# A change to a kernel

A Trainium2 kernel in raw Bass. Each change is traced through the code before it is run; then its result is given, and at the end why.

## The inputs

The reference program's inputs, by name, type and shape:

~~~text
x: float32 [12500, 48]
src: int32 [200000]
dst: int32 [200000]
edge_attr_16: float32 [200000, 16]
edge_attr_32: float32 [200000, 32]
edge_weight1: float32 [200000, 1]
L0_gnn_W1: float32 [128, 128]
L0_gnn_b1: float32 [128]
L0_gnn_W2: float32 [128, 48]
L0_gnn_b2: float32 [48]
L2_gnn_theta_w: float32 [48, 48]
L2_gnn_theta_b: float32 [48]
L2_gnn_phi_w: float32 [48, 48]
L2_gnn_phi_b: float32 [48]
L3_gnn_W1: float32 [112, 128]
L3_gnn_b1: float32 [128]
L3_gnn_W2: float32 [128, 128]
L3_gnn_b2: float32 [128]
L3_gnn_W3: float32 [128, 48]
L3_gnn_b3: float32 [48]
~~~

## The kernel

This version passes the check below. Parts that the changes do not touch are left out, as marked.

~~~python
import concourse.bass as bass
from concourse import mybir
from contextlib import ExitStack
P = 128
D = 48
TJ = 4
CHUNK = P * TJ
CH = 4
GROUP = CH * CHUNK
RING = 2 * CH
NODE_BLOCKS = 7
COUNT_COLS = 32
BIG = 3.0e38
class Chunk:
    def __init__(self, turn, k):
        self.slot = k % RING
        self.turn = turn + k // RING
        self.n = turn * RING + k
        self.half = self.slot // CH
        self.at_group_start = self.slot % CH == 0
        self.fixed = isinstance(self.n, int)
def pipeline(eng, stages, turns, loop_turns=None):
    loop_turns = turns if loop_turns is None else loop_turns
    for k in range(RING):
        for lag, stage in stages:
            if k >= lag:
                stage(Chunk(0, k - lag))
    if loop_turns > 1:
        with eng.Fori(1, loop_turns) as turn:
            for k in range(RING):
                for lag, stage in stages:
                    stage(Chunk(turn, k - lag))
    for turn in range(max(loop_turns, 1), turns):
        for k in range(RING):
            for lag, stage in stages:
                stage(Chunk(turn, k - lag))
    for k in range(max(lag for lag, _ in stages)):
        for lag, stage in stages:
            if k < lag:
                stage(Chunk(turns, k - lag))
def build(nc, x_in, src_in, dst_in, dst_prev_in, ea0_in, ea3_in, w_in,
# ... lines 42 to 44 left out
    ALU = mybir.AluOpType
    ACT = mybir.ActivationFunctionType
    AX = mybir.AxisListType.X
    N = x_in.shape[0]
    B = N // P
    E = dst_in.shape[0]
    EC = E // P
    LO = P
    HI = N // LO
    GROUPS = E // GROUP
    TURNS = GROUPS // 2
    NCH = E // CHUNK
    NQ = B // NODE_BLOCKS
    SPLIT = max(1, TURNS * 7 // 20)
    HID = L0_W1.shape[1]
    ZERO_STEP = next(k for k in (7, 6, 5, 3, 2, 1) if EC // 16 % k == 0)
    assert B % NODE_BLOCKS == 0 and GROUPS % 2 == 0 and NCH % RING == 0
    dram = lambda name, shape, dt: nc.dram_tensor(name, shape, dt, kind="Internal").ap()
    widths = [D, D + 1, D, D]
    table = [dram(f"table{l}", (N, widths[l]), f32) for l in range(4)]
    prefix = [dram(f"prefix{l}", (E, widths[l]), f32) for l in range(4)]
    first_rows = dram("first_rows", (E + N, D), f32)
    spool = dram("spool", (E, D), f32)
    count_dram = dram("count_dram", (2, N), f32)
    same_row = dram("same_row", (E,), bf16)
    restart_row = dram("restart_row", (E,), bf16)
# ... lines 71 to 74 left out
    with ctx:
        def sb(name, shape, dt=f32):
            return ctx.enter_context(nc.sbuf_tensor(name, shape, dt))
        def sem(name):
            return ctx.enter_context(nc.semaphore(name))
# ... lines 80 to 97 left out
        wq = sb("wq", [D, D])
        b1_0 = sb("b1_0", [P, 1])
        b1_3 = sb("b1_3", [P, 1])
        b2_3 = sb("b2_3", [P, 1])
        b2_0 = sb("b2_0", [P, 1, D])
        b3_3 = sb("b3_3", [P, 1, D])
# ... lines 104 to 108 left out
        e_prev = sb("e_prev", [P, EC], i32)
        e_w = sb("e_w", [P, EC])
        e_start = sb("e_start", [P, EC])
        e_max = sb("e_max", [P, EC])
        e_tmp = sb("e_tmp", [P, EC])
        e_half = sb("e_half", [P, EC], bf16)
        e_half2 = sb("e_half2", [P, EC], bf16)
        row_stat = sb("row_stat", [P, 2])
        carry_row = sb("carry_row", [1, 2, P])
        carry_scan = sb("carry_scan", [1, P + 1])
        carry = sb("carry", [P, 1])
        low_ids_i = sb("low_ids_i", [P, LO], i32)
        low_ids = sb("low_ids", [P, LO], bf16)
        high_cols = sb("high_cols", [P, COUNT_COLS])
        low_cols = sb("low_cols", [P, COUNT_COLS])
        high_hot = sb("high_hot", [P, COUNT_COLS, LO], bf16)
        low_hot = sb("low_hot", [P, COUNT_COLS, LO], bf16)
        counts = sb("counts", [HI, 2, LO])
        row_total = sb("row_total", [HI, 1])
        above = sb("above", [P, P])
        node_id_i = sb("node_id_i", [P, B], i32)
        node_id = sb("node_id", [P, B])
        idx = sb("idx", [P, 2, CH * TJ], i32)
        Gs = sb("Gs", [P, RING, TJ * D])
        G = sb("G", [P, RING, TJ, 112])
        K = sb("K", [P, RING, CHUNK])
        H1 = sb("H1", [P, 4, CHUNK])
        H2 = sb("H2", [P, 4, CHUNK])
        S = sb("S", [P, 4, CHUNK])
        O = sb("O", [P, RING, TJ * (D + 1)])
        mask_f = sb("mask_f", [P, 2, GROUP])
        mask_h = mask_f[:, :, :].bitcast(bf16)
        ex = sb("ex", [P, 2, CH, TJ])
        R = sb("R", [P, 2, NODE_BLOCKS, D + 1])
        u = sb("u", [P, 2, NODE_BLOCKS, D])
        u2 = sb("u2", [P, 2, NODE_BLOCKS, D])
        ns = sb("ns", [P, 2, 6, NODE_BLOCKS])
        pT = [ctx.enter_context(nc.psum_tensor(f"pT{i}", [P, CHUNK], f32)) for i in range(2)]
        pH1 = [ctx.enter_context(nc.psum_tensor(f"pH1_{i}", [P, CHUNK], f32)) for i in range(2)]
        pH2 = [ctx.enter_context(nc.psum_tensor(f"pH2_{i}", [P, CHUNK], f32)) for i in range(2)]
        pO = [ctx.enter_context(nc.psum_tensor(f"pO{i}", [P, CHUNK], f32)) for i in range(2)]
# ... lines 150 to 197 left out
        def per_layer(name, layers=(0, 1, 2, 3)):
            return {l: sem(f"{name}{l}") for l in layers}
        def per_half(name, layers):
            return {l: [sem(f"{name}{l}_{i}") for i in range(2)] for l in layers}
        MLP = (0, 3)
# ... lines 203 to 208 left out
        ex_in = per_half("ex_in", (1,))
        gathered = [sem(f"gathered{i}") for i in range(RING)]
        weighted = per_layer("weighted", (1,))
# ... lines 212 to 215 left out
        relu1 = per_layer("relu1_", MLP)
        hidden2 = per_layer("hidden2_", (3,))
        relu2 = per_layer("relu2_", (3,))
        scanned = per_layer("scanned")
# ... lines 220 to 222 left out
        KROWS = {0: 128, 3: 112}
        def column(v):
            return v.rearrange("(h o) -> h o", o=1)
        def on_all(v):
            return v.rearrange("(o d) -> o d", o=1).to_broadcast([P, D])
# ... lines 228 to 238 left out
        ALL_WEIGHTS = 16 * len(weight_loads)
# ... lines 240 to 245 left out
        def _(sp):
# ... lines 247 to 252 left out
            def store_h(v, q):
                sp.wait_ge(h_made[v], q + 1)
                bs = slice(q * NODE_BLOCKS, (q + 1) * NODE_BLOCKS)
                sp.dma_start(table[v].rearrange("(p b) d -> p b d", p=P)[:, bs, :],
                             h[:, bs, 0:widths[v]]).then_inc(h_stored[v], 16)
            for q in range(NQ):
                store_h(0, q)
            def idx_load(turn, half):
                g = turn * 2 + half
                sp.dma_start(idx[:, half, :], src_in[bass.ds(g, 1), :, :].rearrange("o p k -> (o p) k"))\
                  .then_inc(idx_in[half], 16)
            def spool_store(turn, half):
                g = turn * 2 + half
                sp.dma_start(spool_view[bass.ds(g, 1), :, :, :].rearrange("o p c w -> (o p) c w"),
                             Gs[:, half * CH:(half + 1) * CH, :]).then_inc(spool_stored[half], 16)
            def group_gathered(turn, half):
                for s in range(half * CH, (half + 1) * CH):
                    sp.wait_ge(gathered[s], (turn + 1) * (16 * TJ))
                sp.sem_inc(sp_passed, 1)
            idx_load(0, 0)
# ... lines 273 to 287 left out
            for l in range(1, 4):
# ... lines 289 to 292 left out
                def load(turn, half, l=l, ex_view=ex_view):
                    g = turn * 2 + half
                    first_turn = isinstance(turn, int) and turn == 0
                    if not first_turn:
                        for s in range(half * CH, (half + 1) * CH):
                            sp.wait_ge(gathered[s], (l * TURNS + turn) * (16 * TJ))
                        sp.sem_inc(sp_passed, 1)
                    sp.dma_start(idx[:, half, :], src_in[bass.ds(g, 1), :, :].rearrange("o p k -> (o p) k"))\
# ... lines 301 to 315 left out
                    if l == 1:
                        if not first_turn:
                            sp.wait_ge(weighted[l], done)
                            sp.sem_inc(sp_passed, 1)
                        for c in range(CH):
                            sp.dma_start(ex[:, half, c, :],
                                         ex_view[bass.ds(g, 1), :, c, :].rearrange("o p j -> (o p) j"))\
                              .then_inc(ex_in[l][half], 16)
                    if not first_turn:
                        sp.wait_ge(scanned[l], done)
                        sp.sem_inc(sp_passed, 1)
                    rows = P if l in MLP else 64
                    mrow = {1: decay_row, 2: restart_row, 3: same_row}[l]
                    mdst = mask_f[0:rows, half, :] if l == 1 else mask_h[0:rows, half, 0:GROUP]
                    sp.dma_start(mdst, mrow[bass.ds(g * GROUP, GROUP)].rearrange("(o n) -> o n", o=1)
                                 .to_broadcast([rows, GROUP])).then_inc(mask_in[half], 16)
                def store(turn, half, l=l, rows_view=rows_view):
                    g = turn * 2 + half
                    sp.wait_ge(rows_copied[l], turn * RING + (half + 1) * CH)
                    sp.sem_inc(sp_passed, 1)
                    W = TJ * widths[l]
                    sp.dma_start(rows_view[bass.ds(g, 1), :, :, :].rearrange("o p c w -> (o p) c w"),
                                 O[:, half * CH:(half + 1) * CH, 0:W]).then_inc(rows_stored[half], 16)
# ... lines 339 to 355 left out
            for half in range(2):
                sp.wait_ge(rows_stored[half], 16 * TURNS * 4)
            for l in range(4):
                sp.wait_ge(h_stored[l], 16 * NQ)
# ... lines 360 to 362 left out
        def _(pool):
            pool.memset(ident[:, :], 0.0).then_inc(ident_set, 1)
            pool.wait_ge(ident_set, 1)
            pool.affine_select(out=ident[:, :], in_=ident[:, :], compare_op=ALU.not_equal, fill=1.0,
                               base=0, pattern=[[-1, P]], channel_multiplier=1).then_inc(ident_done, 1)
            pool.iota(low_ids_i[:, :], pattern=[[1, LO]], base=0, channel_multiplier=0).then_inc(node_id_set, 1)
            pool.iota(node_id_i[:, :], pattern=[[1, B]], base=0, channel_multiplier=B).then_inc(node_id_set, 1)
            pool.memset(above[:, :], 1.0).then_inc(ident_set, 1)
# ... lines 371 to 374 left out
            def scatter(v, q):
                pool.wait_ge(h_made[v], q + 1)
                for b in range(q * NODE_BLOCKS, (q + 1) * NODE_BLOCKS):
                    pool.indirect_dma_start(first_rows, bass.IndirectOffsetOnAxis(ap=first_edge[:, b:b + 1], axis=0),
                                            h[:, b, 0:D], None).then_inc(h_scattered[v], 16)
            pool.wait_ge(G_zeroed, 1)
            for l in range(4):
                pool.wait_ge(h_stored[l], 16 * NQ)
                def gather(c, l=l):
                    if c.at_group_start:
                        pool.wait_ge(idx_in[c.half], (l * TURNS + c.turn + 1) * 16)
                    if l == 0:
                        if not (c.fixed and c.n < RING) and c.at_group_start:
# ... lines 388 to 391 left out
                    for j in range(TJ):
                        k = (c.slot % CH) * TJ + j
                        rows = Gs[:, c.slot, j * D:(j + 1) * D] if l == 0 else G[:, c.slot, j, 0:widths[l]]
                        pool.indirect_dma_start(rows, None, table[l],
                                                bass.IndirectOffsetOnAxis(ap=idx[:, c.half, k:k + 1], axis=0))\
                            .then_inc(gathered[c.slot], 16)
                if l > 0:
                    pipeline(pool, [(0, gather)], TURNS)
# ... lines 400 to 409 left out
                for half in range(2):
                    pool.wait_ge(rows_stored[half], 16 * TURNS * (l + 1))
                v = l + 1
                for q in range(NQ):
# ... lines 414 to 425 left out
        def _(act):
            def sqrt_var(v, q):
                act.wait_ge(var_made[v], q + 1)
                act.activation(ns[:, q % 2, 2, :], ns[:, q % 2, 1, :], ACT.Sqrt, bias=eps[:, :], scale=1.0 / D)\
                   .then_inc(sd_made[v], 1)
            act.dma_start(e_w[:, :], w_in.rearrange("(p c) -> p c", p=P)).then_inc(w_edge_in, 16)
            for part, data in weight_loads:
                act.dma_start(part, data).then_inc(weights_in, 16)
            for q in range(NQ):
                sqrt_var(0, q)
# ... lines 436 to 446 left out
            act.wait_ge(ends_made, 1)
            act.dma_start(count_dram.rearrange("a (h l) -> h a l", l=LO), counts[:, :, :]).then_inc(ends_stored, 16)
            act.wait_ge(ends_stored, 16)
            act.dma_start(count[:, :], count_dram[0, :].rearrange("(p b) -> p b", p=P)).then_inc(ends_in, 16)
# ... lines 451 to 470 left out
            act.wait_ge(weights_in, ALL_WEIGHTS)
            def load_rows_0(turn, pair):
                half, k = divmod(2 * pair, CH)
                g = turn * 2 + half
                if k == 0:
                    act.wait_ge(spool_stored[half], (turn + 1) * 16)
                    act.sem_inc(act_passed, 1)
                for part, view in ((0, spool_view), (1, first_flat)):
                    act.dma_start(G0[:, 2 * pair:2 * pair + 2, part * TJ * D:(part + 1) * TJ * D],
                                  view[bass.ds(g, 1), :, k:k + 2, :].rearrange("o p c w -> (o p) c w"))\
                       .then_inc(rows_in[pair], 16)
            def load_features_0(turn, half):
                g = turn * 2 + half
                if not (isinstance(turn, int) and turn == 0):
                    done = turn * RING + (half - 1) * CH
                    act.wait_ge(hidden1[0], done)
                    act.wait_ge(scanned[0], done)
                    act.sem_inc(act_passed, 1)
                ks = K[:, half * CH:(half + 1) * CH, :].rearrange("k c n -> k (c n)")
                act.dma_start(ks[48:64, :], ea0_in[0:16, bass.ds(g * GROUP, GROUP)]).then_inc(ea_in[0][half], 16)
                act.dma_start(ks[112:128, :], ea0_in[16:32, bass.ds(g * GROUP, GROUP)]).then_inc(ea_in[0][half], 16)
                act.dma_start(mask_h[:, half, 0:GROUP],
                              same_row[bass.ds(g * GROUP, GROUP)].rearrange("(o n) -> o n", o=1)
                              .to_broadcast([P, GROUP])).then_inc(mask_in[half], 16)
            def next_features_0(c):
                if c.at_group_start and not (c.fixed and c.turn + 1 >= TURNS):
                    load_features_0(c.turn + 1, c.half)
            def next_rows_0(c):
                if c.slot % 2 and not (c.fixed and c.turn + 1 >= TURNS):
                    load_rows_0(c.turn + 1, c.slot // 2)
            def store_rows_0(c):
                if c.slot % CH == CH - 1:
                    act.wait_ge(rows_copied[0], c.n + 1)
                    act.sem_inc(act_passed, 1)
                    g = c.turn * 2 + c.half
                    view = prefix[0].rearrange("(g c p j) d -> g p c (j d)", c=CH, p=P, j=TJ)
                    act.dma_start(view[bass.ds(g, 1), :, :, :].rearrange("o p c w -> (o p) c w"),
                                  O[:, c.half * CH:(c.half + 1) * CH, 0:TJ * D]).then_inc(rows_stored[c.half], 16)
            act.wait_ge(same_stored, 32)
            act.wait_ge(h_scattered[0], 16 * B)
            act.wait_ge(G_zeroed, 1)
            for half in range(2):
                load_features_0(0, half)
            for pair in range(RING // 2):
                load_rows_0(0, pair)
            for l in range(4):
                def copy_src(c, l=l):
                    act.wait_ge(transposed[l], c.n + 1)
                    if not (c.fixed and c.n < RING):
                        act.wait_ge(hidden1[l], c.n - (RING - 1))
                    first = 64 if l == 0 else 0
                    act.activation(K[first:first + D, c.slot, :], pT[c.slot % 2][0:D, :], ACT.Copy).then_inc(src_copied[l], 1)
                def relu_1(c, l=l):
                    act.wait_ge(hidden1[l], c.n + 1)
                    if not (c.fixed and c.n < 4):
                        act.wait_ge(scanned[l] if l == 0 else hidden2[l], c.n - 3)
                    act.activation(H1[:, c.slot % 4, :], pH1[c.slot % 2][:, :], ACT.Relu,
                                   bias=(b1_0 if l == 0 else b1_3)[:, :]).then_inc(relu1[l], 1)
                def relu_2(c, l=l):
                    act.wait_ge(hidden2[l], c.n + 1)
                    if not (c.fixed and c.n < 4):
                        act.wait_ge(scanned[l], c.n - 3)
                    act.activation(H2[:, c.slot % 4, :], pH2[c.slot % 2][:, :], ACT.Relu, bias=b2_3[:, :])\
                       .then_inc(relu2[l], 1)
                def copy_rows(c, l=l):
                    act.wait_ge(rows_made[l], c.n + 1)
                    if c.at_group_start and not (c.fixed and c.n < RING):
                        act.wait_ge(rows_stored[c.half], (l * TURNS + c.turn) * 16)
                    W = TJ * widths[l]
                    act.activation(O[:, c.slot, 0:W], pO[c.slot % 2][:, 0:W], ACT.Copy).then_inc(rows_copied[l], 1)
                stages = {0: [(2, next_rows_0), (6, next_features_0), (0, copy_src), (1, relu_1), (3, copy_rows),
                              (4, store_rows_0)],
                          1: [(3, copy_rows)],
                          2: [(0, copy_src), (3, copy_rows)],
                          3: [(0, copy_src), (1, relu_1), (3, copy_rows), (1, relu_2)]}[l]
                pipeline(act, stages, TURNS, TURNS - 1 if l == 0 else TURNS)
                v = l + 1
                for q in range(NQ):
                    if v == 2:
                        act.wait_ge(elu_arg, q + 1)
                        act.activation(u2[:, q % 2, :, :], u2[:, q % 2, :, :], ACT.Exp).then_inc(elu_exp, 1)
                    if v == 3:
                        for i in range(2):
                            act.wait_ge(hT_made, 2 * q + i + 1)
                            if q:
                                act.wait_ge(theta_h, q)
                            act.activation(K[0:D, i, :], pT[i][0:D, :], ACT.Copy).then_inc(hT_copied, 1)
                    if v < 4:
                        sqrt_var(v, q)
        @block.tensor
        def _(pe):
            def count_edges(k, start, stop):
                last = pe.matmul(pO[0][0:HI, 0:LO], high_hot[:, k, 0:HI], low_hot[:, k, :], start=start, stop=stop)
                if k % HALF == HALF - 1:
                    last.then_inc(hot_counted, 1)
            HALF = COUNT_COLS // 2
            steps = EC // COUNT_COLS
# ... lines 568 to 587 left out
            for l in range(4):
                rows_T = 112 if l in MLP else widths[l]
                def transpose_rows(c, l=l, rows_T=rows_T):
                    if l > 0:
                        pe.wait_ge(gathered[c.slot], (l * TURNS + c.turn + 1) * (16 * TJ))
                    elif c.slot % 2 == 0:
                        pe.wait_ge(rows_in[c.slot // 2], (c.turn + 1) * 32)
                    if l == 3 and c.at_group_start:
                        pe.wait_ge(first_in[l][c.half], (c.turn + 1) * (16 * CH))
                    if l == 1:
                        pe.wait_ge(weighted[l], c.n + 1)
                    if not (c.fixed and c.n < 2):
                        if l in MLP:
                            pe.wait_ge(dst_spread[l], c.n - 1)
                        if l != 1:
                            pe.wait_ge(src_copied[l], c.n - 1)
                        else:
                            pe.wait_ge(scanned[l], c.n - 1)
                    pe.sem_inc(pe_passed, 1)
                    o = pT[c.slot % 2][:, :].rearrange("k (p j) -> k p j", j=TJ)
                    oX = pH2[c.slot % 2][:, :].rearrange("k (p j) -> k p j", j=TJ)
                    for j in range(TJ):
                        if l == 0:
                            pe.transpose(o[0:D, :, j], G0[:, c.slot, j * D:(j + 1) * D], ident[:, :])
                            last = pe.transpose(oX[0:D, :, j], G0[:, c.slot, (TJ + j) * D:(TJ + j + 1) * D],
                                                ident[:, :])
                        else:
                            last = pe.transpose(o[0:rows_T, :, j], G[:, c.slot, j, 0:rows_T], ident[:, :])
                    last.then_inc(transposed[l], 1)
                def layer_1(c, l=l):
                    pe.wait_ge(src_copied[l], c.n + 1)
                    if l in MLP:
                        pe.wait_ge(dst_spread[l], c.n + 1)
                        if c.at_group_start:
                            pe.wait_ge(ea_in[l][c.half], (c.turn + 1) * (32 if l == 0 else 16))
                    if not (c.fixed and c.n < 2):
                        pe.wait_ge(relu1[l] if l in MLP else scanned[l], c.n - 1)
                    if l in MLP:
                        k = KROWS[l]
                        w = w1_0 if l == 0 else w1_3
                        pe.matmul(pH1[c.slot % 2][:, :], w[0:k, :], K[0:k, c.slot, :], start=True, stop=True)\
                          .then_inc(hidden1[l], 1)
                    else:
                        pe.sem_inc(pe_passed, 1)
                        pe.matmul(pH1[c.slot % 2][0:D, :], wq[:, :], K[0:D, c.slot, :], start=True, stop=True)\
                          .then_inc(hidden1[l], 1)
                def layer_2(c, l=l):
                    pe.wait_ge(relu1[l], c.n + 1)
                    if not (c.fixed and c.n < 2):
                        pe.wait_ge(relu2[l], c.n - 1)
                    pe.matmul(pH2[c.slot % 2][:, :], w2_3[:, :], H1[:, c.slot % 4, :], start=True, stop=True)\
                      .then_inc(hidden2[l], 1)
                def make_rows(c, l=l):
                    pe.wait_ge(scanned[l], c.n + 1)
                    if not (c.fixed and c.n < 2):
                        pe.wait_ge(rows_copied[l], c.n - 1)
                    pe.sem_inc(pe_passed, 1)
                    w = widths[l]
                    s = S[:, c.slot % 4, :].rearrange("k (p j) -> k p j", j=TJ)
                    for j in range(TJ):
                        o = pO[c.slot % 2][:, j * w:(j + 1) * w]
                        if l in MLP:
                            last = pe.matmul(o, s[:, :, j], (w2_0 if l == 0 else w3_3)[:, :], start=True, stop=True)
                        else:
                            last = pe.transpose(o, s[0:w, :, j], ident[0:w, 0:w])
                    last.then_inc(rows_made[l], 1)
                if l == 2:
                    pe.wait_ge(wq_made, 1)
                stages = {0: [(0, transpose_rows), (1, layer_1), (3, make_rows)],
                          1: [(0, transpose_rows), (3, make_rows)],
                          2: [(0, transpose_rows), (1, layer_1), (3, make_rows)],
                          3: [(0, transpose_rows), (1, layer_1), (3, make_rows), (1, layer_2)]}[l]
                pipeline(pe, stages, TURNS)
                if l == 2:
                    pe.wait_ge(src_copied[2], NCH)
                    pe.wait_ge(rows_copied[2], NCH)
                    for q in range(NQ):
                        for i in range(2):
# ... lines 666 to 668 left out
                            for k in ks:
                                last = pe.transpose(pT[i][0:D, (k - 4 * i) * P:(k - 4 * i + 1) * P],
                                                    h[:, q * NODE_BLOCKS + k, 0:D], ident[:, :])
                            last.then_inc(hT_made, 1)
                        pe.wait_ge(hT_copied, 2 * q + 2)
                        if q >= 2:
                            pe.wait_ge(last_rows_used[3], q - 1)
                        for k in range(NODE_BLOCKS):
                            last = pe.matmul(pO[q % 2][:, k * D:(k + 1) * D],
                                             K[0:D, k // 4, (k % 4) * P:(k % 4 + 1) * P], thetaT[:, :],
                                             start=True, stop=True)
                        last.then_inc(theta_h, 1)
        @block.vector
        def _(dve):
            own = [0]
            def link(ins):
                own[0] += 1
                ins.then_inc(vector_done, 1)
                dve.wait_ge(vector_done, own[0])
# ... lines 688 to 692 left out
            def over_features(v):
                return v.rearrange("p (b o) -> p b o", o=1).to_broadcast([P, NODE_BLOCKS, D])
            def layernorm(v, q):
                bs = slice(q * NODE_BLOCKS, (q + 1) * NODE_BLOCKS)
                s = q % 2
                link(dve.tensor_reduce(ns[:, s, 0, :], x[:, bs, :], AX, ALU.add))
                link(dve.tensor_scalar(ns[:, s, 0, :], ns[:, s, 0, :], 1.0 / D, None, ALU.mult))
                link(dve.tensor_tensor(u[:, s, :, :], x[:, bs, :], over_features(ns[:, s, 0, :]), ALU.subtract))
                link(dve.tensor_tensor(u2[:, s, :, :], u[:, s, :, :], u[:, s, :, :], ALU.mult))
                dve.tensor_reduce(ns[:, s, 1, :], u2[:, s, :, :], AX, ALU.add).then_inc(var_made[v], 1)
            def finish_norm(v, q):
                bs = slice(q * NODE_BLOCKS, (q + 1) * NODE_BLOCKS)
                s = q % 2
                dve.wait_ge(sd_made[v], q + 1)
                link(dve.reciprocal(ns[:, s, 3, :], ns[:, s, 2, :]))
                dve.scalar_tensor_tensor(h[:, bs, 0:D], u[:, s, :, :], 0.0, over_features(ns[:, s, 3, :]),
                                         ALU.max, ALU.mult).then_inc(h_made[v], 1)
            for q in range(NQ):
                if q < 2:
                    dve.wait_ge(x_loaded[q], 16)
                layernorm(0, q)
                if q:
                    finish_norm(0, q - 1)
            finish_norm(0, NQ - 1)
            dve.wait_ge(edges_in, 32)
            link(dve.tensor_tensor(e_start[:, :], e_dst[:, :], e_prev[:, :], ALU.not_equal))
            dve.tensor_scalar(e_half[:, :], e_start[:, :], -1.0, 1.0, ALU.mult, ALU.add).then_inc(same_made, 1)
            dve.tensor_scalar(e_half2[:, :], e_start[:, :], -BIG, None, ALU.mult).then_inc(same_made, 1)
            shift = LO.bit_length() - 1
            dve.wait_ge(node_id_set, 2)
            link(dve.tensor_copy(low_ids[:, :], low_ids_i[:, :]))
            link(dve.tensor_copy(node_id[:, :], node_id_i[:, :]))
            link(dve.tensor_scalar(e_prev[:, :], e_dst[:, :], shift, None, ALU.arith_shift_right))
            link(dve.tensor_scalar(e_dst[:, :], e_dst[:, :], LO - 1, None, ALU.bitwise_and))
            link(dve.tensor_copy(e_max[:, :], e_prev[:, :]))
            link(dve.tensor_copy(e_tmp[:, :], e_dst[:, :]))
            HALF = COUNT_COLS // 2
            def one_hots(i, fixed):
                for k in range(COUNT_COLS):
                    if k % HALF == 0 and not fixed:
                        dve.wait_ge(hot_counted, i * 2 + (k // HALF - 1))
                        dve.sem_inc(dve_passed, 1)
                    if k == 0:
                        if not fixed:
                            dve.wait_ge(hot_made, i * 2)
                        cols = bass.ds(i * COUNT_COLS, COUNT_COLS)
                        dve.tensor_copy(high_cols[:, :], e_max[:, cols]).then_inc(cols_copied, 1)
                        dve.tensor_copy(low_cols[:, :], e_tmp[:, cols]).then_inc(cols_copied, 1)
                        dve.wait_ge(cols_copied, i * 2 + 2)
                        dve.sem_inc(dve_passed, 1)
                    dve.tensor_scalar(high_hot[:, k, :], low_ids[:, :], high_cols[:, k:k + 1], None, ALU.is_equal)
                    last = dve.tensor_scalar(low_hot[:, k, :], low_ids[:, :], low_cols[:, k:k + 1], None,
                                             ALU.is_equal)
                    if k % HALF == HALF - 1:
                        last.then_inc(hot_made, 1)
            steps = EC // COUNT_COLS
            one_hots(0, True)
            with dve.Fori(1, steps) as i:
                one_hots(i, False)
            dve.wait_ge(hot_counted, 2 * steps)
            link(dve.tensor_copy(counts[:, 0, :], pO[0][0:HI, 0:LO]))
            dve.tensor_reduce(row_total[:, :], counts[:, 0, :], AX, ALU.add).then_inc(totals_made, 1)
            link(dve.memset(high_hot[:, 0, :], 1.0))
            dve.wait_ge(totals_summed, 1)
            link(dve.tensor_copy(row_total[:, :], pO[1][0:HI, 0:1]))
            dve.tensor_tensor_scan(counts[:, 1, :], high_hot[0:HI, 0, :], counts[:, 0, :], row_total[:, :],
                                   ALU.mult, ALU.add).then_inc(ends_made, 1)
            dve.wait_ge(ends_in, 32)
            link(dve.tensor_scalar(filled[:, :], count[:, :], 0.0, None, ALU.is_gt))
            link(dve.tensor_scalar(empty[:, :], filled[:, :], -1.0, 1.0, ALU.mult, ALU.add))
            link(dve.tensor_scalar(last_edge[:, :], end[:, :], -1.0, 0.0, ALU.add, ALU.max))
            link(dve.tensor_scalar(node_tmp[:, :], count[:, :], 1.0, None, ALU.max))
            link(dve.reciprocal(inv_count[:, :], node_tmp[:, :]))
            link(dve.tensor_tensor(end[:, :], end[:, :], count[:, :], ALU.subtract))
            link(dve.tensor_scalar(node_id[:, :], node_id[:, :], float(E), None, ALU.add))
            link(dve.tensor_tensor(end[:, :], end[:, :], node_id[:, :], ALU.subtract))
            link(dve.tensor_tensor(end[:, :], end[:, :], filled[:, :], ALU.mult))
            dve.tensor_tensor(first_edge[:, :], end[:, :], node_id[:, :], ALU.add).then_inc(places_made, 1)
            dve.wait_ge(w_edge_in, 16)
            link(dve.tensor_scalar(e_tmp[:, :], e_start[:, :], -BIG, None, ALU.mult))
            link(dve.tensor_tensor_scan(e_max[:, :], e_tmp[:, :], e_w[:, :], -BIG, ALU.add, ALU.max))
            link(dve.tensor_copy(row_stat[:, 1:2], e_max[:, EC - 1:EC]))
            dve.tensor_reduce(row_stat[:, 0:1], e_tmp[:, :], AX, ALU.min).then_inc(carry_made, 1)
            link(dve.memset(carry_scan[:, 0:1], -BIG))
            dve.wait_ge(carry_hop[1], 16)
            dve.tensor_tensor_scan(carry_scan[:, 1:P + 1], carry_row[:, 0, :], carry_row[:, 1, :], -BIG,
                                   ALU.add, ALU.max).then_inc(carry_made, 1)
            dve.wait_ge(carry_hop[3], 16)
            link(dve.tensor_tensor_scan(e_max[:, :], e_tmp[:, :], e_w[:, :], carry[:, :], ALU.add, ALU.max))
            dve.tensor_tensor(e_tmp[:, :], e_w[:, :], e_max[:, :], ALU.subtract).then_inc(ex_arg_made, 1)
            link(dve.tensor_copy(row_stat[:, 0:1], carry[:, :]))
            dve.wait_ge(ex_made, 1)
            link(dve.tensor_tensor(e_w[:, 1:EC], e_max[:, 0:EC - 1], e_max[:, 1:EC], ALU.subtract))
            link(dve.tensor_tensor(e_w[:, 0:1], carry[:, :], e_max[:, 0:1], ALU.subtract))
            dve.tensor_scalar(e_w[:, :], e_w[:, :], 0.0, None, ALU.min).then_inc(ex_arg_made, 1)
            dve.wait_ge(ex_made, 2)
            link(dve.tensor_scalar(e_start[:, :], e_start[:, :], -1.0, 1.0, ALU.mult, ALU.add))
            dve.tensor_tensor(e_max[:, :], e_max[:, :], e_start[:, :], ALU.mult).then_inc(decay_made, 1)
            dve.wait_ge(weights_in, ALL_WEIGHTS)
            dve.tensor_tensor(wq[:, :], phiT[:, :], thetaT[:, :], ALU.subtract).then_inc(wq_made, 1)
            link(dve.tensor_tensor(tb[:, :, :], tb[:, :, :], pb[:, :, :], ALU.add))
            for l in range(4):
                def weight_rows(c, l=l):
                    dve.wait_ge(gathered[c.slot], (l * TURNS + c.turn + 1) * (16 * TJ))
                    if c.at_group_start:
                        dve.wait_ge(ex_in[l][c.half], (c.turn + 1) * (16 * CH))
                    g = G[:, c.slot, :, 0:D + 1]
                    e = ex[:, c.half, c.slot % CH, :].rearrange("p (j o) -> p j o", o=1).to_broadcast([P, TJ, D + 1])
                    dve.tensor_tensor(g, g, e, ALU.mult).then_inc(weighted[l], 1)
                def mask_of(c, rows, l=l):
                    m = mask_f if l == 1 else mask_h
                    k = c.slot % CH
                    return m[rows, c.half, k * CHUNK:(k + 1) * CHUNK]
                def spread_dst(c, l=l):
                    if c.at_group_start:
                        dve.wait_ge(mask_in[c.half], (l * TURNS + c.turn + 1) * 16)
                    dve.wait_ge(transposed[l], c.n + 1)
                    if not (c.fixed and c.n == 0):
                        dve.wait_ge(dst_spread[l], c.n)
                    if not (c.fixed and c.n < RING):
                        dve.wait_ge(hidden1[l], c.n - (RING - 1))
                    r = slice(0, D) if l == 0 else slice(64, 64 + D)
                    first_T = (pH2 if l == 0 else pT)[c.slot % 2]
                    dve.tensor_tensor_scan(K[r, c.slot, :], mask_of(c, r), first_T[r, :],
                                           K[r, (c.slot - 1) % RING, CHUNK - 1:CHUNK], ALU.mult, ALU.add)\
                       .then_inc(dst_spread[l], 1)
                def scan(c, l=l):
                    if l not in MLP and c.at_group_start:
                        dve.wait_ge(mask_in[c.half], (l * TURNS + c.turn + 1) * 16)
                    dve.wait_ge({0: relu1, 1: transposed, 2: hidden1, 3: relu2}[l][l], c.n + 1)
                    if not (c.fixed and c.n == 0):
                        dve.wait_ge(scanned[l], c.n)
                    if not (c.fixed and c.n < 4):
                        dve.wait_ge(rows_made[l], c.n - 3)
                    r = slice(0, P if l in MLP else widths[l])
                    data = {0: H1[:, c.slot % 4, :], 1: pT[c.slot % 2][r, :], 2: pH1[c.slot % 2][r, :],
                            3: H2[:, c.slot % 4, :]}[l]
                    op0, op1 = (ALU.add, ALU.max) if l == 2 else (ALU.mult, ALU.add)
                    dve.tensor_tensor_scan(S[r, c.slot % 4, :], mask_of(c, r), data,
                                           S[r, (c.slot - 1) % 4, CHUNK - 1:CHUNK], op0, op1)\
                       .then_inc(scanned[l], 1)
                stages = {0: [(0, spread_dst), (2, scan)],
                          1: [(0, weight_rows), (1, scan)],
                          2: [(2, scan)],
                          3: [(0, spread_dst), (2, scan)]}[l]
                pipeline(dve, stages, TURNS)
                v = l + 1
                for q in range(NQ + 1):
                    if v < 4 and q:
                        finish_norm(v, q - 1)
                    if q == NQ:
                        break
                    s = q % 2
                    bs = slice(q * NODE_BLOCKS, (q + 1) * NODE_BLOCKS)
                    rows = R[:, s, :, 0:D]
                    dve.wait_ge(last_rows_in[v][s], (q // 2 + 1) * 16 * NODE_BLOCKS)
                    if v == 1:
                        link(dve.tensor_tensor(u[:, s, :, :], rows, over_features(filled[:, bs]), ALU.mult))
                        link(dve.tensor_tensor(x[:, bs, :], x[:, bs, :], u[:, s, :, :], ALU.add))
                        link(dve.tensor_tensor(u2[:, s, :, :], over_features(count[:, bs]),
                                               b2_0[:, :, :].to_broadcast([P, NODE_BLOCKS, D]), ALU.mult))
                        dve.tensor_tensor(x[:, bs, :], x[:, bs, :], u2[:, s, :, :], ALU.add)\
                           .then_inc(last_rows_used[v], 1)
                        dve.wait_ge(last_rows_used[v], q + 1)
                    elif v == 2:
                        den = ns[:, s, 4, :]
                        link(dve.tensor_tensor(den, R[:, s, :, D], filled[:, bs], ALU.mult))
                        link(dve.tensor_tensor(den, den, empty[:, bs], ALU.add))
                        link(dve.reciprocal(ns[:, s, 5, :], den))
                        link(dve.tensor_tensor(ns[:, s, 5, :], ns[:, s, 5, :], filled[:, bs], ALU.mult))
                        link(dve.tensor_tensor(u[:, s, :, :], rows, over_features(ns[:, s, 5, :]), ALU.mult))
                        dve.tensor_scalar(u2[:, s, :, :], u[:, s, :, :], 0.0, None, ALU.min).then_inc(elu_arg, 1)
                        dve.wait_ge(elu_exp, q + 1)
                        link(dve.scalar_tensor_tensor(u[:, s, :, :], u[:, s, :, :], 0.0, u2[:, s, :, :],
# ... lines 867 to 891 left out
def kernel(**inputs):
# ... lines 893 to 899 left out
    N = P * blocks
    assert N > n_nodes
    edges = np.asarray(inputs["src"]).shape[0]
    E = -(-edges // (2 * GROUP)) * 2 * GROUP
    def padded(a, fill):
        a = np.asarray(a)
        return np.concatenate([a, np.full((E - edges,) + a.shape[1:], fill, a.dtype)])
# ... lines 907 to 926 left out
    for name, a in arrays.items():
        a = np.ascontiguousarray(a)
        given[f"in_{name}_dram"] = a
        args.append(nc.dram_tensor(f"in_{name}_dram", a.shape, _mybir.dt.from_np(a.dtype), kind="ExternalInput").ap())
    args.append(nc.dram_tensor("out_dram", (N, D), _mybir.dt.float32, kind="ExternalOutput").ap())
# ... lines 932 to 935 left out
~~~

## The check

Each version is built for the chip and then run in the instruction-level simulator with its race detector on. The run must end, and the outputs must be finite and agree with the reference within bounds. A version can fail by a data race, a semaphore race, a deadlock, NaN or inf, wrong values, a read of memory that it has not written, or a refusal by the build. The simulator fills memory that was never written with NaN and refuses most reads of bytes that still belong to an earlier tile.

## Change 1, to the kernel above

~~~diff
--- before.py
+++ after.py
@@ -55,7 +55,7 @@
     TURNS = GROUPS // 2
     NCH = E // CHUNK
     NQ = B // NODE_BLOCKS
-    SPLIT = max(1, TURNS * 7 // 20)
+    SPLIT = max(1, TURNS * 3 // 8)
     HID = L0_W1.shape[1]
     ZERO_STEP = next(k for k in (7, 6, 5, 3, 2, 1) if EC // 16 % k == 0)
     assert B % NODE_BLOCKS == 0 and GROUPS % 2 == 0 and NCH % RING == 0
@@ -118,7 +118,7 @@
         carry_scan = sb("carry_scan", [1, P + 1])
         carry = sb("carry", [P, 1])
         low_ids_i = sb("low_ids_i", [P, LO], i32)
-        low_ids = sb("low_ids", [P, LO], bf16)
+        low_ids = sb("low_ids", [P, LO], bf16)[:, :]
         high_cols = sb("high_cols", [P, COUNT_COLS])
         low_cols = sb("low_cols", [P, COUNT_COLS])
         high_hot = sb("high_hot", [P, COUNT_COLS, LO], bf16)
@@ -133,7 +133,6 @@
         G = sb("G", [P, RING, TJ, 112])
         K = sb("K", [P, RING, CHUNK])
         H1 = sb("H1", [P, 4, CHUNK])
-        H2 = sb("H2", [P, 4, CHUNK])
         S = sb("S", [P, 4, CHUNK])
         O = sb("O", [P, RING, TJ * (D + 1)])
         mask_f = sb("mask_f", [P, 2, GROUP])
@@ -496,7 +495,11 @@
                 if c.at_group_start and not (c.fixed and c.turn + 1 >= TURNS):
                     load_features_0(c.turn + 1, c.half)
             def next_rows_0(c):
-                if c.slot % 2 and not (c.fixed and c.turn + 1 >= TURNS):
+                last_group = c.fixed and c.turn + 2 == TURNS and c.half == 1
+                if c.slot % 2 and not (c.fixed and c.turn + 1 >= TURNS) and not last_group:
+                    load_rows_0(c.turn + 1, c.slot // 2)
+            def last_rows_0(c):
+                if c.slot % 2 and c.fixed and c.turn + 2 == TURNS and c.half == 1:
                     load_rows_0(c.turn + 1, c.slot // 2)
             def store_rows_0(c):
                 if c.slot % CH == CH - 1:
@@ -522,25 +525,35 @@
                     act.activation(K[first:first + D, c.slot, :], pT[c.slot % 2][0:D, :], ACT.Copy).then_inc(src_copied[l], 1)
                 def relu_1(c, l=l):
                     act.wait_ge(hidden1[l], c.n + 1)
+                    bank = pH1[c.slot % 2]
+                    if l == 0:
+                        act.activation(bank[:, :], bank[:, :], ACT.Relu, bias=b1_0[:, :]).then_inc(relu1[l], 1)
+                        return
                     if not (c.fixed and c.n < 4):
-                        act.wait_ge(scanned[l] if l == 0 else hidden2[l], c.n - 3)
-                    act.activation(H1[:, c.slot % 4, :], pH1[c.slot % 2][:, :], ACT.Relu,
-                                   bias=(b1_0 if l == 0 else b1_3)[:, :]).then_inc(relu1[l], 1)
+                        act.wait_ge(hidden2[l], c.n - 3)
+                    act.activation(H1[:, c.slot % 4, :], bank[:, :], ACT.Relu, bias=b1_3[:, :])\
+                       .then_inc(relu1[l], 1)
                 def relu_2(c, l=l):
                     act.wait_ge(hidden2[l], c.n + 1)
-                    if not (c.fixed and c.n < 4):
-                        act.wait_ge(scanned[l], c.n - 3)
-                    act.activation(H2[:, c.slot % 4, :], pH2[c.slot % 2][:, :], ACT.Relu, bias=b2_3[:, :])\
-                       .then_inc(relu2[l], 1)
+                    bank = pH2[c.slot % 2]
+                    act.activation(bank[:, :], bank[:, :], ACT.Relu, bias=b2_3[:, :]).then_inc(relu2[l], 1)
+                def weight_rows(c, l=l):
+                    act.wait_ge(gathered[c.slot], (l * TURNS + c.turn + 1) * (16 * TJ))
+                    if c.at_group_start:
+                        act.wait_ge(ex_in[l][c.half], (c.turn + 1) * (16 * CH))
+                    for j in range(TJ):
+                        g = G[:, c.slot, j, 0:D + 1]
+                        last = act.activation(g, g, ACT.Copy, scale=ex[:, c.half, c.slot % CH, j:j + 1])
+                    last.then_inc(weighted[l], 1)
                 def copy_rows(c, l=l):
                     act.wait_ge(rows_made[l], c.n + 1)
                     if c.at_group_start and not (c.fixed and c.n < RING):
                         act.wait_ge(rows_stored[c.half], (l * TURNS + c.turn) * 16)
                     W = TJ * widths[l]
                     act.activation(O[:, c.slot, 0:W], pO[c.slot % 2][:, 0:W], ACT.Copy).then_inc(rows_copied[l], 1)
-                stages = {0: [(2, next_rows_0), (6, next_features_0), (0, copy_src), (1, relu_1), (3, copy_rows),
+                stages = {0: [(2, next_rows_0), (5, last_rows_0), (6, next_features_0), (0, copy_src), (1, relu_1), (3, copy_rows),
                               (4, store_rows_0)],
-                          1: [(3, copy_rows)],
+                          1: [(0, weight_rows), (3, copy_rows)],
                           2: [(0, copy_src), (3, copy_rows)],
                           3: [(0, copy_src), (1, relu_1), (3, copy_rows), (1, relu_2)]}[l]
                 pipeline(act, stages, TURNS, TURNS - 1 if l == 0 else TURNS)
@@ -621,7 +634,7 @@
                         if c.at_group_start:
                             pe.wait_ge(ea_in[l][c.half], (c.turn + 1) * (32 if l == 0 else 16))
                     if not (c.fixed and c.n < 2):
-                        pe.wait_ge(relu1[l] if l in MLP else scanned[l], c.n - 1)
+                        pe.wait_ge(relu1[l] if l == 3 else scanned[l], c.n - 1)
                     if l in MLP:
                         k = KROWS[l]
                         w = w1_0 if l == 0 else w1_3
@@ -634,7 +647,7 @@
                 def layer_2(c, l=l):
                     pe.wait_ge(relu1[l], c.n + 1)
                     if not (c.fixed and c.n < 2):
-                        pe.wait_ge(relu2[l], c.n - 1)
+                        pe.wait_ge(scanned[l], c.n - 1)
                     pe.matmul(pH2[c.slot % 2][:, :], w2_3[:, :], H1[:, c.slot % 4, :], start=True, stop=True)\
                       .then_inc(hidden2[l], 1)
                 def make_rows(c, l=l):
@@ -720,7 +733,7 @@
             dve.tensor_scalar(e_half2[:, :], e_start[:, :], -BIG, None, ALU.mult).then_inc(same_made, 1)
             shift = LO.bit_length() - 1
             dve.wait_ge(node_id_set, 2)
-            link(dve.tensor_copy(low_ids[:, :], low_ids_i[:, :]))
+            link(dve.tensor_copy(low_ids, low_ids_i[:, :]))
             link(dve.tensor_copy(node_id[:, :], node_id_i[:, :]))
             link(dve.tensor_scalar(e_prev[:, :], e_dst[:, :], shift, None, ALU.arith_shift_right))
             link(dve.tensor_scalar(e_dst[:, :], e_dst[:, :], LO - 1, None, ALU.bitwise_and))
@@ -740,8 +753,8 @@
                         dve.tensor_copy(low_cols[:, :], e_tmp[:, cols]).then_inc(cols_copied, 1)
                         dve.wait_ge(cols_copied, i * 2 + 2)
                         dve.sem_inc(dve_passed, 1)
-                    dve.tensor_scalar(high_hot[:, k, :], low_ids[:, :], high_cols[:, k:k + 1], None, ALU.is_equal)
-                    last = dve.tensor_scalar(low_hot[:, k, :], low_ids[:, :], low_cols[:, k:k + 1], None,
+                    dve.tensor_scalar(high_hot[:, k, :], low_ids, high_cols[:, k:k + 1], None, ALU.is_equal)
+                    last = dve.tensor_scalar(low_hot[:, k, :], low_ids, low_cols[:, k:k + 1], None,
                                              ALU.is_equal)
                     if k % HALF == HALF - 1:
                         last.then_inc(hot_made, 1)
@@ -792,13 +805,6 @@
             dve.tensor_tensor(wq[:, :], phiT[:, :], thetaT[:, :], ALU.subtract).then_inc(wq_made, 1)
             link(dve.tensor_tensor(tb[:, :, :], tb[:, :, :], pb[:, :, :], ALU.add))
             for l in range(4):
-                def weight_rows(c, l=l):
-                    dve.wait_ge(gathered[c.slot], (l * TURNS + c.turn + 1) * (16 * TJ))
-                    if c.at_group_start:
-                        dve.wait_ge(ex_in[l][c.half], (c.turn + 1) * (16 * CH))
-                    g = G[:, c.slot, :, 0:D + 1]
-                    e = ex[:, c.half, c.slot % CH, :].rearrange("p (j o) -> p j o", o=1).to_broadcast([P, TJ, D + 1])
-                    dve.tensor_tensor(g, g, e, ALU.mult).then_inc(weighted[l], 1)
                 def mask_of(c, rows, l=l):
                     m = mask_f if l == 1 else mask_h
                     k = c.slot % CH
@@ -825,14 +831,13 @@
                     if not (c.fixed and c.n < 4):
                         dve.wait_ge(rows_made[l], c.n - 3)
                     r = slice(0, P if l in MLP else widths[l])
-                    data = {0: H1[:, c.slot % 4, :], 1: pT[c.slot % 2][r, :], 2: pH1[c.slot % 2][r, :],
-                            3: H2[:, c.slot % 4, :]}[l]
+                    data = {0: pH1, 1: pT, 2: pH1, 3: pH2}[l][c.slot % 2][r, :]
                     op0, op1 = (ALU.add, ALU.max) if l == 2 else (ALU.mult, ALU.add)
                     dve.tensor_tensor_scan(S[r, c.slot % 4, :], mask_of(c, r), data,
                                            S[r, (c.slot - 1) % 4, CHUNK - 1:CHUNK], op0, op1)\
                        .then_inc(scanned[l], 1)
                 stages = {0: [(0, spread_dst), (2, scan)],
-                          1: [(0, weight_rows), (1, scan)],
+                          1: [(1, scan)],
                           2: [(2, scan)],
                           3: [(0, spread_dst), (2, scan)]}[l]
                 pipeline(dve, stages, TURNS)
~~~

### Trace

1. Hunks in order.
 - `SPLIT` becomes `TURNS * 3 // 8`.
 - `low_ids` becomes an access pattern; three DVE uses drop `[:, :]`.
 - `H2` is removed.
 - `next_rows_0` skips one case; new `last_rows_0` at lag 5 on ACT touches G0 and `rows_in[pair]`.
 - `relu_1` for l=0 works in place in pH1; `relu_2` works in place in pH2.
 - `weight_rows` moves from DVE to ACT: G, `ex`, `weighted`.
 - PE `layer_1` waits on `scanned` for l=0; `layer_2` waits on `scanned`.
 - DVE `scan` reads pH1, pT, pH1, pH2; layer 1 stages shrink.

2. `SPLIT`: its uses are left out, so only its value can be stated. TURNS=40 gives 15 instead of 14. Nothing printed decides more.

3. `low_ids`: same tensor, bf16, [128,128]. It is written by `link(dve.tensor_copy(low_ids, low_ids_i[:, :]))` before `one_hots`, and the link waits for completion. Closed. The printed readers of `H2` were `relu_2` and `scan`, and both are changed.

4. In-place relu, layer 0. Is pH1 overwritten before it is scanned? Chunk 0 and chunk 2 share bank pH1[0]. PE writes chunk 2 after `pe.wait_ge(scanned[0], 1)`, so chunk 0 has been scanned. Chunk 3 waits for 2 and chunk 9 waits for 8. ACT reads and writes after `hidden1[0] >= n+1`, and DVE scans after `relu1[0] >= n+1`. Each bank passes PE, ACT, DVE, PE. The dropped wait guarded an H1 slot that layer 0 no longer uses. The ACT output is fp32, so the PSUM write rule for 4-byte dtypes holds. The scan has one PSUM tensor input, and its mask and initial value are in SBUF.

5. Could the longer PE wait deadlock? At PE step k, `layer_1(k-1)` needs the scan of chunk k-3. That scan runs at DVE step k-1, after `spread_dst(k-1)`, which needs only transposes PE issued at step k-1. The scan also needs `rows_made >= (k-3)-3`, which is chunk k-7, made at PE step k-4. No cycle.

6. Layer 3: `layer_2(n)` waits for `scanned >= n-1`, chunk n-2, the last reader of that pH2 bank. At PE step k it needs scan k-3, which `make_rows(k-3)` just before it has already required. H1 keeps `hidden2 >= n-3`. Layer 3's transposes use pT, since only l=0 writes `oX` in pH2. At the change of layer, layer 2's first write of pH1 follows layer 0's `make_rows`, which waited for every scan. Closed.

7. `weight_rows` on ACT. Per chunk there are four ACTIVATEs on columns j, each [128,49], with a [128,1] scale from `ex`. They touch disjoint columns, and `last` carries the increment. ScalarE's queue is strict FIFO by the Trainium skill's PSUM page, so the j=3 increment stands behind the other three. PE waits for `weighted >= n+1`, and `ex` is refilled after SP waits on `weighted`. At ACT step k, `copy_rows(k-3)` follows `weight_rows(k)`, which needs only gathers. The gather guards are partly left out. Scaling by a [P,1] operand is an ACTIVATE feature; whether the builder takes it with `Copy` is not shown.

8. `last_rows_0`: is each pair loaded exactly once for the last turn? ACT runs layer 0 with `pipeline(act, stages, TURNS, TURNS - 1)`. Take TURNS=10. The prologue is turn 0, `Fori(1, 9)` covers turns 1 to 8, and the unrolled tail is turn 9.
 - Loop turn 8, k=7, lag 2: `Chunk(turn, 5)` has slot 5 and a register `n`, so `fixed` is False. `last_group` is False, and `load_rows_0(turn+1, 2)` loads pair 2 for turn 9.
 - Tail turn 9, k=1, lag 2: `Chunk(9, -1)` is slot 7, turn 8, fixed, half 1. `last_group` is true and the load is skipped.
 - Tail k=2, lag 5: `Chunk(9, -3)` is slot 5, turn 9-1=8, fixed, half 1, and 8+2==10. `load_rows_0(9, 2)` is issued again.
 - Tail k=4, lag 5: slot 7, turn 8: pair 3 is loaded, once.
 So pair 2 is loaded twice for the last turn. The skip in `next_rows_0` covers slot 5 only if that chunk is fixed, but at lag 2 it was issued inside the hardware loop.

9. Does a small TURNS avoid this? With TURNS=2 the loop is absent: slot 5 of turn 0 is fixed at lag 2, skipped, and loaded once at lag 5. With TURNS of 4 or more the loop exists and the double load stands. TURNS is E/4096 and its value is not printed; fractions such as 7/20 and 3/8 suggest many turns.

10. Does anything order the two loads? Both write `G0[:, 4:6, ...]`, both parts. Between them ACT runs tail k=0 and k=1, waiting on `transposed`, `hidden1`, `rows_made`, `rows_copied` and, in a feature load, `scanned`. All of these concern chunks before slot 4 of turn 9. ACT never waits on `rows_in[2]`, and PE's wait for `rows_in[2] >= 320` comes only at slot 4 of turn 9. Both loads go out from ACT, but the Trainium skill's DMA page says DMAs on one queue are not ordered in their writes and only the completion semaphore orders them. The two writes of the same bytes are therefore unordered.

11. The reader is exposed too. PE waits for `(9+1)*32 = 320`, which the first load alone satisfies, and then transposes slots 4 and 5. The second load brings `rows_in[2]` to 352 and nothing makes PE wait for it, so its write may overlap those reads. Sixteen-count completions of both loads can also mix in the wait at 320, which is a semaphore ambiguity. The values written are identical, so wrong numbers are not the expected sign. The extra count is not waited for in later turns, so no deadlock follows.

12. Ranking. The overlapping DMA writes into G0 slots 4 and 5 come first, as soon as the second load is issued in ACT's last turn; the read overlap on PE comes next. The mixed completions on `rows_in[2]` are the second candidate, seen at PE's wait. The PSUM rework and the ACT weighting close. The forecast is a data race on G0, with a semaphore race as the alternative and a pass for a test of two turns.

Verdict before the run: it fails with a data race (chance of passing: 9 in 100).

### Result

The version failed with a data race.

~~~text
RaceCondition: Single-core race (core 0)
WRITE(G) without proper synchronization with prior op WRITE(G) that updates rows_in2 to 1552, but this WRITE only waited on rows_in2 >= 1536. Both are SDMA packets (numbered per (queue, engine) ring, over the whole run, in the order their producers registered them): prior is packets on HWDGE queue of Activation (qActDynamicHW) engines 0,1,2,3,4,5,6,7,8,9,10,11,12,13,14,15 (#818 on engine 0); current is packets on HWDGE queue of Activation (qActDynamicHW) engines 0,1,2,3,4,5,6,7,8,9,10,11,12,13,14,15 (#821 on engine 0): same ring (engine 0), but no packet from #818 up to (not including) #821 ca [cut]
Prior Instruction I-3945 : ACT DMACopy out=[dt.float32@G_set+1792:[[3584, 128], [448, 2], [1, 192]], R64[Activation_bcreg0_lo:Activation_bcreg0_hi]] in=[dt.float32@spool_set:R[Activation_tmp_3943][[192, 128], [24576, 2], [1, 192]], R64[Activation_bcreg0_lo:Activation_bcreg0_hi]] queue=qActDynamicHW mode=Copy oob_is_err=True cce_op=AluOpType.bypass single_packet=False ant_dge_precooked=True  update:S[rows_in2]+=16
Current Instruction I-3982 : ACT DMACopy out=[dt.float32@G_set+1792:[[3584, 128], [448, 2], [1, 192]]] in=[dt.float32@spool_set+9535488:[[192, 128], [24576, 2], [1, 192]]] queue=qActDynamicHW mode=Copy oob_is_err=True cce_op=AluOpType.bypass single_packet=False ant_dge_precooked=True  update:S[rows_in2]+=16
~~~

## Trying a fix

Steps 8 and 10 found it: the prior write lifts `rows_in2` to 1552 = 48·32+16, while the current write's 1536 covers turns 0 to 47. Its `spool` offset 9535488 is group 97, turn 48, pair 2. `TURNS - 1` leaves slot 5 in the loop; it must be fixed.

~~~diff
--- before.py
+++ after.py
@@ -557,5 +557,5 @@
                           2: [(0, copy_src), (3, copy_rows)],
                           3: [(0, copy_src), (1, relu_1), (3, copy_rows), (1, relu_2)]}[l]
-                pipeline(act, stages, TURNS, TURNS - 1 if l == 0 else TURNS)
+                pipeline(act, stages, TURNS, TURNS - 2 if l == 0 else TURNS)
                 v = l + 1
                 for q in range(NQ):
~~~

With 49 turns the loop ends at turn 46 and turns 47 and 48 are unrolled. Slots 5 and 7 of turn 47 are then fixed: skipped at lag 2, each loaded once at lag 5, before PE reaches slots 4 and 6 of turn 48. `rows_in[2]` ends at 1568. Two turns still work. The remaining risks are a fault hidden behind the first, such as the `Copy` scaling on ACT, and left-out lines. Chance of passing: 88 in 100.

The patched version passed the check.

The run confirms that fixing turn 47 removes the race; it was not run on a chip. The patch cures the fault: each pair is loaded once per turn and both late loads stay. It gives up one loop turn, now unrolled. "it must be fixed" is too strong: narrowing both tests from `c.half == 1` to `c.slot == RING - 1` would also give one load. PE may reach its wait for slots 4 and 6 before those loads land; the wait on `rows_in` holds the transposes until they do.

## Why change 1 failed

The rule is the Trainium skill's, on its DMA page: one queue does not order the writes of two DMAs, and only the full completion count does. Before the change `next_rows_0` alone issued the loads for every turn after turn 0, once per pair and turn, after `copy_src` had waited for the old rows to be transposed. On a chip, increments of the second load can fill PE's wait before all engines finish the first. Stale rows are then possible; not run on a chip.

The trace in hindsight. The forecast was right. Steps 8 and 10 decided it, and step 8's pair 2 is the message's pair.

Step 3 is false in "readers of `H2` were `relu_2` and `scan`": `relu_2` wrote it. Step 5 is false in "needs only transposes": `spread_dst` also waits on `mask_in`, `dst_spread` and `hidden1`. Step 7 is false in "needs only gathers": `weight_rows` also waits on `ex_in` at a group start. Step 10 is false in "in a feature load, `scanned`": slot 0 reaches lag 6 at k=6, before the first load, and slot 4 at tail k=2, after `last_rows_0`, so none lies between. Its `rows_copied` is not waited for in tail k=0 or k=1 either: `store_rows_0` waits only at slots 3 and 7, at k=7 and k=3, so that wait falls in the rest of the loop's k=7, where `copy_rows` for slot 4 also waits on `rows_stored`.

The result settles step 9: TURNS is 49. The mixed completions of step 11 are absent from the patched version, where every wait on `rows_in` needs all increments of its turn. Steps 2 and 7 touched left-out lines.

To carry over. When a stage is moved to another lag under a test of `c.fixed`, list for each slot whether the old lag issues it inside the hardware loop and the new lag in the unrolled tail, and count that each load is issued exactly once.
